# Moving activation-part and weight DMAs from the sync queue to the scalar queue, writing one key row block with ScalarE copies instead of a DMA, and dropping the padding rows for unused expert blocks

A Trainium2 kernel in raw Bass, reviewed for correctness before it was run.

## The reference

~~~python
import numpy as np
import jax
import jax.numpy as jnp
def _softmax(x, axis=-1):
    return jax.nn.softmax(x, axis=axis)
def _gelu(x):
    return jax.nn.gelu(x, approximate=True)
def _silu(x):
    return jax.nn.silu(x)
def _sigmoid(x):
    return jax.nn.sigmoid(x)
def _layernorm(x, axis=-1, eps=1e-05):
    m = jnp.mean(x, axis=axis, keepdims=True)
    v = jnp.var(x, axis=axis, keepdims=True)
    return (x - m) / jnp.sqrt(v + eps)
def _scatter_add(tgt, idx, src, axis=0):
    return tgt.at[idx].add(src)
def _segment_sum(src, seg, n):
    return jax.ops.segment_sum(src, seg, n)
kernel_name = 'mk_prb_d1_jaxref_r8_8be2cf'
def setup_inputs(seed: int=0):
    np.random.seed(seed)
    _w = jnp.asarray
    def _L0_attn_setup():
        import jax, jax.numpy as jnp
        import numpy as np
        N_EMBD = 128
        N_HEAD = 16
        HEAD_DIM = N_EMBD // N_HEAD
        KV_RANK = 32
        Q_RANK = 64
        ROPE_DIM = 32
        B, T = (2, 256)
        EPS = 1e-06
        def _rope_tables(T, dim):
            inv_freq = 1.0 / 10000.0 ** (np.arange(0, dim, 2, dtype=np.float32) / dim)
            t = np.arange(T, dtype=np.float32)
            freqs = np.outer(t, inv_freq)
            emb = np.concatenate([freqs, freqs], -1)
            return (jnp.asarray(np.cos(emb)), jnp.asarray(np.sin(emb)))
        def _apply_rope(x, cos, sin):
            d2 = x.shape[-1] // 2
            x1, x2 = (x[..., :d2], x[..., d2:])
            rot = jnp.concatenate([-x2, x1], axis=-1)
            return x * cos[None, None, :, :] + rot * sin[None, None, :, :]
        key = jax.random.key(seed)
        ks = jax.random.split(key, 10)
        def w(k, fan_in, fan_out):
            return jax.random.normal(k, (fan_in, fan_out), dtype=jnp.float32) * fan_in ** (-0.5)
        return {'x': jax.random.normal(ks[0], (B, T, N_EMBD), dtype=jnp.float32), 'W_kv': w(ks[1], N_EMBD, KV_RANK), 'g_kv': jnp.ones((KV_RANK,), dtype=jnp.float32), 'W_kdec': w(ks[2], KV_RANK, N_HEAD * HEAD_DIM), 'W_vdec': w(ks[3], KV_RANK, N_HEAD * HEAD_DIM), 'W_q': w(ks[4], N_EMBD, Q_RANK), 'W_qdec': w(ks[5], Q_RANK, N_HEAD * HEAD_DIM), 'W_krope': w(ks[6], N_EMBD, N_HEAD * ROPE_DIM), 'W_qrope': w(ks[7], Q_RANK, N_HEAD * ROPE_DIM), 'W_o': w(ks[8], N_HEAD * HEAD_DIM, N_EMBD)}
    _L0_attn_in = _L0_attn_setup()
    def _L0_ffn_setup():
        import jax, jax.numpy as jnp
        import numpy as np
        B, S, H = (2, 256, 128)
        F = 512
        E = 8
        TOP_K = 2
        SHARED_SCALE = 0.1
        EPS = 1e-09
        def _moe_forward(x3, Wg, W1, b1, W2, b2, Ws1, bs1, Ws2, bs2):
            b, s, h = x3.shape
            x = x3.reshape(-1, h)
            T = x.shape[0]
            logits = x @ Wg
            probs = jax.nn.softmax(logits, axis=-1)
            vals, idx = jax.lax.top_k(probs, TOP_K)
            weights = vals / (jnp.sum(vals, axis=-1, keepdims=True) + EPS)
            cw = jnp.zeros((T, E), dtype=x.dtype).at[jnp.arange(T)[:, None], idx].set(weights)
            hpre = jnp.einsum('th,ehf->tef', x, W1) + b1
            act = jax.nn.silu(hpre)
            y = jnp.einsum('tef,efh->teh', act, W2) + b2
            out = jnp.einsum('te,teh->th', cw, y)
            shared = jax.nn.silu(x @ Ws1 + bs1) @ Ws2 + bs2
            out = out + SHARED_SCALE * shared
            return out.reshape(b, s, h)
        key = jax.random.key(seed)
        ks = jax.random.split(key, 10)
        sc = 0.02
        return {'hidden_states': jax.random.normal(ks[0], (B, S, H), dtype=jnp.float32), 'Wg': jax.random.normal(ks[1], (H, E), dtype=jnp.float32) * sc, 'W1': jax.random.normal(ks[2], (E, H, F), dtype=jnp.float32) * sc, 'b1': jnp.zeros((E, F), dtype=jnp.float32), 'W2': jax.random.normal(ks[3], (E, F, H), dtype=jnp.float32) * sc, 'b2': jnp.zeros((E, H), dtype=jnp.float32), 'Ws1': jax.random.normal(ks[4], (H, F), dtype=jnp.float32) * sc, 'bs1': jnp.zeros((F,), dtype=jnp.float32), 'Ws2': jax.random.normal(ks[5], (F, H), dtype=jnp.float32) * sc, 'bs2': jnp.zeros((H,), dtype=jnp.float32)}
    _L0_ffn_in = _L0_ffn_setup()
    _d = {'L0_attn_x': _L0_attn_in['x'], 'L0_attn_W_kv': _L0_attn_in['W_kv'], 'L0_attn_g_kv': _L0_attn_in['g_kv'], 'L0_attn_W_kdec': _L0_attn_in['W_kdec'], 'L0_attn_W_vdec': _L0_attn_in['W_vdec'], 'L0_attn_W_q': _L0_attn_in['W_q'], 'L0_attn_W_qdec': _L0_attn_in['W_qdec'], 'L0_attn_W_krope': _L0_attn_in['W_krope'], 'L0_attn_W_qrope': _L0_attn_in['W_qrope'], 'L0_attn_W_o': _L0_attn_in['W_o'], 'L0_ffn_Wg': _L0_ffn_in['Wg'], 'L0_ffn_W1': _L0_ffn_in['W1'], 'L0_ffn_b1': _L0_ffn_in['b1'], 'L0_ffn_W2': _L0_ffn_in['W2'], 'L0_ffn_b2': _L0_ffn_in['b2'], 'L0_ffn_Ws1': _L0_ffn_in['Ws1'], 'L0_ffn_bs1': _L0_ffn_in['bs1'], 'L0_ffn_Ws2': _L0_ffn_in['Ws2'], 'L0_ffn_bs2': _L0_ffn_in['bs2']}
    _x0 = _d['L0_attn_x']
    _d['L0_attn_x'] = jax.random.normal(jax.random.fold_in(jax.random.key(seed), 1), (16, 256, 128), dtype=_x0.dtype)
    del _x0
    return _d
def reference(L0_attn_x, L0_attn_W_kv, L0_attn_g_kv, L0_attn_W_kdec, L0_attn_W_vdec, L0_attn_W_q, L0_attn_W_qdec, L0_attn_W_krope, L0_attn_W_qrope, L0_attn_W_o, L0_ffn_Wg, L0_ffn_W1, L0_ffn_b1, L0_ffn_W2, L0_ffn_b2, L0_ffn_Ws1, L0_ffn_bs1, L0_ffn_Ws2, L0_ffn_bs2):
    def _L0_attn_ref(x, W_kv, g_kv, W_kdec, W_vdec, W_q, W_qdec, W_krope, W_qrope, W_o):
        import jax, jax.numpy as jnp
        import numpy as np
        N_EMBD = 128
        N_HEAD = 16
        HEAD_DIM = N_EMBD // N_HEAD
        KV_RANK = 32
        Q_RANK = 64
        ROPE_DIM = 32
        B, T = (2, 256)
        EPS = 1e-06
        def _rope_tables(T, dim):
            inv_freq = 1.0 / 10000.0 ** (np.arange(0, dim, 2, dtype=np.float32) / dim)
            t = np.arange(T, dtype=np.float32)
            freqs = np.outer(t, inv_freq)
            emb = np.concatenate([freqs, freqs], -1)
            return (jnp.asarray(np.cos(emb)), jnp.asarray(np.sin(emb)))
        def _apply_rope(x, cos, sin):
            d2 = x.shape[-1] // 2
            x1, x2 = (x[..., :d2], x[..., d2:])
            rot = jnp.concatenate([-x2, x1], axis=-1)
            return x * cos[None, None, :, :] + rot * sin[None, None, :, :]
        Bx, Tx, C = x.shape
        kv_c = x @ W_kv
        kv_c = kv_c * jax.lax.rsqrt(jnp.mean(kv_c * kv_c, axis=-1, keepdims=True) + EPS) * g_kv
        q_c = x @ W_q
        def heads(y, d):
            return y.reshape(Bx, Tx, N_HEAD, d).transpose(0, 2, 1, 3)
        k_content = heads(kv_c @ W_kdec, HEAD_DIM)
        v = heads(kv_c @ W_vdec, HEAD_DIM)
        q_content = heads(q_c @ W_qdec, HEAD_DIM)
        k_rope = heads(x @ W_krope, ROPE_DIM)
        q_rope = heads(q_c @ W_qrope, ROPE_DIM)
        cos, sin = _rope_tables(Tx, ROPE_DIM)
        q_rope = _apply_rope(q_rope, cos, sin)
        k_rope = _apply_rope(k_rope, cos, sin)
        q = jnp.concatenate([q_content, q_rope], axis=-1)
        k = jnp.concatenate([k_content, k_rope], axis=-1)
        scale = 1.0 / jnp.sqrt(jnp.float32(q.shape[-1]))
        scores = jnp.einsum('bhqd,bhkd->bhqk', q, k) * scale
        causal = jnp.tril(jnp.ones((Tx, Tx), dtype=bool))
        scores = jnp.where(causal[None, None], scores, jnp.float32(-jnp.inf))
        attn = jax.nn.softmax(scores, axis=-1)
        out = jnp.einsum('bhqk,bhkd->bhqd', attn, v)
        out = out.transpose(0, 2, 1, 3).reshape(Bx, Tx, N_HEAD * HEAD_DIM)
        return out @ W_o
    def _L0_ffn_ref(hidden_states, Wg, W1, b1, W2, b2, Ws1, bs1, Ws2, bs2):
        import jax, jax.numpy as jnp
        import numpy as np
        B, S, H = (2, 256, 128)
        F = 512
        E = 8
        TOP_K = 2
        SHARED_SCALE = 0.1
        EPS = 1e-09
        def _moe_forward(x3, Wg, W1, b1, W2, b2, Ws1, bs1, Ws2, bs2):
            b, s, h = x3.shape
            x = x3.reshape(-1, h)
            T = x.shape[0]
            logits = x @ Wg
            probs = jax.nn.softmax(logits, axis=-1)
            vals, idx = jax.lax.top_k(probs, TOP_K)
            weights = vals / (jnp.sum(vals, axis=-1, keepdims=True) + EPS)
            cw = jnp.zeros((T, E), dtype=x.dtype).at[jnp.arange(T)[:, None], idx].set(weights)
            hpre = jnp.einsum('th,ehf->tef', x, W1) + b1
            act = jax.nn.silu(hpre)
            y = jnp.einsum('tef,efh->teh', act, W2) + b2
            out = jnp.einsum('te,teh->th', cw, y)
            shared = jax.nn.silu(x @ Ws1 + bs1) @ Ws2 + bs2
            out = out + SHARED_SCALE * shared
            return out.reshape(b, s, h)
        return _moe_forward(hidden_states, Wg, W1, b1, W2, b2, Ws1, bs1, Ws2, bs2)
    x = L0_attn_x
    xn = _layernorm(x, axis=-1)
    x = x + _L0_attn_ref(xn, L0_attn_W_kv, L0_attn_g_kv, L0_attn_W_kdec, L0_attn_W_vdec, L0_attn_W_q, L0_attn_W_qdec, L0_attn_W_krope, L0_attn_W_qrope, L0_attn_W_o) + _L0_ffn_ref(xn, L0_ffn_Wg, L0_ffn_W1, L0_ffn_b1, L0_ffn_W2, L0_ffn_b2, L0_ffn_Ws1, L0_ffn_bs1, L0_ffn_Ws2, L0_ffn_bs2)
    return x
_drawn_inputs = setup_inputs
def setup_inputs(seed=0):
    import zlib
    import numpy as np
    out = dict(_drawn_inputs(seed))
    spreads = {'L0_attn_g_kv': (1.0, 0.2),
     'L0_ffn_b1': (0.0, 0.504),
     'L0_ffn_b2': (0.0, 0.1),
     'L0_ffn_bs1': (0.0, 0.8),
     'L0_ffn_bs2': (0.0, 0.8)}
    factors = {'L0_ffn_Ws1': 8.0, 'L0_ffn_Ws2': 8.0}
    for name, (base, spread) in spreads.items():
        noise = np.random.default_rng([zlib.crc32(name.encode()), seed]).standard_normal(out[name].shape)
        drawn = base * np.exp(spread * noise) if base else spread * noise
        out[name] = jnp.asarray(drawn.astype(out[name].dtype))
    for name, factor in factors.items():
        out[name] = (out[name] * factor).astype(out[name].dtype)
    return out
~~~

## The kernel before

This version passed the check below.

Parts that the change does not touch are left out, as marked.

~~~python
import math
from contextlib import ExitStack
import concourse.bass as bass
from concourse import mybir
F32 = mybir.dt.float32
F32R = mybir.dt.float32r
BF16 = mybir.dt.bfloat16
I32 = mybir.dt.int32
U32 = mybir.dt.uint32
ALU = mybir.AluOpType
ACT = mybir.ActivationFunctionType
AX = mybir.AxisListType
P = 128
B, T, C = 16, 256, 128
NT = T // P
TILES = B * NT
H, DC, DR = 16, 8, 32
D = DC + DR
HD = H * DC
RKV, RQ = 32, 64
E, F = 8, 512
FC = F // P
NE = E + 1
SCALE = float(D) ** -0.5
NEG = -1.0e30
KQ = 3 * D
KK = KQ + 2
GH = H // 2
PG = 4
VW = 32
V_SLOTS, P_SLOTS = 3, 8
SMW = RKV + RQ + E
LN_EPS, RMS_EPS, TOP_EPS = 1e-5, 1e-6, 1e-9
SMALL_STEPS = 9
STACK_STEPS = 3
INIT = 1 + 1 + 2
HEADS_OF = (range(0, 6), range(6, 11), range(11, 16))
TG = H // 3 + 1
HP = 3 * TG
STEPS = H
SHIFT = 6
MAX_AT = 9
ORDERS = (("q", 0), ("q", 1), ("k", 0), ("k", 1))
PROJ_AT = {4: 0, 7: 1, 10: 2, 13: 3}
PIECE_AT = {5: (0, 0), 6: (0, 1), 8: (1, 0), 9: (1, 1), 11: (2, 0), 12: (2, 1), 14: (3, 0), 15: (3, 1)}
ROPED_AT = {7: (2, 0), 10: (2, 1), 13: (2, 2), 0: (1, 3)}
TURNED_AT = {9: (2, 0, 0), 10: (2, 0, 1), 12: (2, 1, 0), 13: (2, 1, 1), 15: (2, 2, 0), 0: (1, 2, 1),
             2: (1, 3, 0), 3: (1, 3, 1)}
PART_AT = {1: (0, 0), 9: (0, 1)}
MROWS_AT = {3: (0, 0), 11: (0, 1)}
PV_AT = {12: (0, 0), 15: (0, 1), 4: (1, 2), 7: (1, 3)}
READ_AT = {0: (1, 0), 8: (1, 1)}
BACK_AT = {1: (1, 0), 9: (1, 1)}
NORMED_AT = {2: (1, 0), 10: (1, 1)}
TURN_STEP, PUT_STEP, WO_STEP, ADD_STEP = 11, 12, 13, 14
NORM_STEP, XN_STEP, XT_STEP, XL_STEP, SM_STEP, SUM_STEP, SMALL_STEP, QK_STEP = 3, 12, 14, 15, 0, 1, 2, 3
BIAS_STEP = 6
ROUTE_AT = {3: 0, 4: 1, 7: 2, 10: 3, 12: 4, 13: 5, 14: 6}
EXP_STEP, POS_STEP = 3, 13
PIECE_STEP = 4
SPLIT_AT = {8: 0, 11: 1}
SCATTER_AT = (3, 5, 7, 10)
PROJ_UNITS = 4 * NT
def units_at(s):
    units = [(1, ("m", s - MAX_AT)) if s >= MAX_AT else (0, ("m", s - MAX_AT + H))]
    if s in MROWS_AT:
        ahead, half = MROWS_AT[s]
        units.append((ahead, ("n", half)))
    if s in TURNED_AT:
        ahead, order, half = TURNED_AT[s]
        units.append((ahead, ("t", order, half)))
# ... lines 72 to 76 left out
B_BANKS = 3
UNIT_NO = {}
# ... lines 79 to 83 left out
UNIT_AT = {k: unit for unit, k in UNIT_NO.items()}
FREE_NO = {k: sum(UNIT_AT[i][1][0] in "mt" for i in range(k % B_BANKS, k + 1, B_BANKS)) for k in UNIT_AT}
def bank_of(k):
    return k % B_BANKS
SLOTS = 4 * P
NB = (2 * TILES * P - E) // SLOTS + E
CHUNKS = TILES // 4
PASSES = [("s", 0), ("s", 1)] + [("r", i) for i in range(NB)] + [("s", c) for c in range(2, CHUNKS)]
NP = len(PASSES)
CAP = TILES * P + SLOTS
FULL = 2 * TILES * P // SLOTS
ROWS = E * CAP + (NB - FULL) * SLOTS
FILLS = E + NB - FULL
GT = 8
GROUPS = TILES // GT
SEGS = GROUPS * E
READY = [2 * GT * P * (q + 1) // SLOTS + E - 1 for q in range(GROUPS)]
ADD_AT = {17: ((0, 0),), 18: ((0, 1),), 19: ((1, 0),), 20: ((1, 1),), 21: ((2, 0),), 22: ((2, 1),), 23: ((3, 0),),
          24: ((3, 1),), 25: ((4, 0), (4, 1)), 26: ((5, 0),), 27: ((5, 1),), 28: ((6, 0),), 29: ((6, 1),),
          30: ((7, 0), (7, 1))}
STORE_AT = {19: 0, 21: 1, 27: 2, 28: 3, 29: 4, 30: 5}
TABLE = 2 * GT * E * E // 2
W_TURN = 0
X_AT = (0, 2, 8, 16, 24, 32)
LIST_AT = {(14, 5): 0, (14, 6): 1, (14, 8): 2, (14, 9): 3, (14, 12): 4, (14, 14): 5, (15, 11): 7, (15, 13): 8,
# ... lines 109 to 115 left out
class Chain:
    def __init__(self, eng, sem, b, per_batch):
        self.eng, self.sem, self.b, self.per, self.n = eng, sem, b, per_batch, 0
    def add(self, ins):
        self.n += 1
        ins.then_inc(self.sem, 1)
        return self.n
    def need(self, n=None):
        self.eng.wait_ge(self.sem, self.b * self.per + (self.n if n is None else n))
def build(nc, x, W_kv, g_kv, W_kdec, W_vdec, W_q, W_qdec, W_krope, W_qrope, W_o,
          Wg, W1, b1, W2, b2, Ws1, bs1, Ws2, bs2, rope, out):
    x_d = x.rearrange("b (j p) c -> p (b j) c", p=P)
    out_d = out.rearrange("b (j p) c -> p (b j) c", p=P)
    parts_d = nc.dram_tensor("xn_parts", (P, 2, B * T), F32R).ap()
    rows_d = nc.dram_tensor("expert_rows", (ROWS, C), F32).ap()
    outs_d = nc.dram_tensor("expert_outs", (NB * SLOTS, C), F32).ap()
    w_d = nc.dram_tensor("weight_parts", (NE, P, 2, 2 * F), F32R).ap()
    with ExitStack() as ctx:
        def sb(name, shape, dt):
            return ctx.enter_context(nc.sbuf_tensor(name, shape, dt))
        def sem(name):
            return ctx.enter_context(nc.semaphore(name))
# ... lines 138 to 156 left out
        QK = sb("QK", [P, 2, 2, H, T], F32R)
# ... lines 158 to 240 left out
        banks = [ctx.enter_context(nc.psum_tensor(f"bank{i}", [P, 512], F32)) for i in range(8)]
        B_PS, ST_PS, PV_PS = (banks[2], banks[3], banks[7]), banks[4:6], banks[6]
        N_X = len(X_AT) - 1
# ... lines 244 to 270 left out
        s_smT = sem("small_stacks_turned")
        s_afill = sem("small_bank_filled")
        s_pfill = sem("projection_bank_filled")
        s_pfree = [sem(f"projection_bank{i}_free") for i in range(2)]
        s_bfill = sem("stack_bank_filled")
        s_bfree = [sem(f"stack_bank{i}_free") for i in range(B_BANKS)]
        s_rot = sem("heads_rotated")
        s_v = sem("values_ready")
        s_hi = sem("heads_high_ready")
        s_rk = {s: [sem(f"heads_{s}{i}_stacked") for i in range(3)] for s in ("q0", "q1", "k")}
        s_ones = sem("ones_rows_set")
        s_nm = sem("parted_max_ready")
        s_mT = sem("max_rows_ready")
        s_mrow = [sem(f"max_rows{i}_placed") for i in range(2)]
        s_st = sem("scores_done")
        s_exp = sem("probs_ready")
        s_pv = sem("head_values_done")
        s_ev = sem("group_values_read")
        s_bk = sem("group_values_turned")
# ... lines 290 to 334 left out
        WB_LOADS = 4
# ... lines 336 to 338 left out
        def group_at(b):
            return (b - 1) // 4 if b >= 1 and b % 4 == 1 and b < B else None
        def weights_at(b):
            return b - W_TURN if 0 <= b - W_TURN < NE else None
        def first_of(m):
# ... lines 344 to 350 left out
        def is_shared(m):
            return 0 <= m < NP and PASSES[m][0] == "s"
        def stored_before(b, par):
            return 8 * (b - par)
        def scores_of(b, s):
            return (b, s - SHIFT) if s >= SHIFT else (b - 1, s - SHIFT + H)
        def scattered_at(b, s):
            if 2 <= b < 14 and s in SCATTER_AT:
                return (b - 2) // 4, ((b - 2) % 4 * len(SCATTER_AT) + SCATTER_AT.index(s),)
            if b in (14, 15) and s % 2 == 0:
                return GROUPS - 1, ((b - 14) * 8 + s // 2,)
            return None, ()
        def raw_no(beta, order, half):
            return 8 * beta + 2 * order + half
        def parts_of(beta, side):
            if side == "k":
                return hs[:, 1, :, :], ls[:, 1, :, :]
            return (hs_odd[:, :, :], ls_odd[:, :, :]) if beta % 2 else (hs[:, 0, :, :], ls[:, 0, :, :])
        def stacked(beta, side):
            return (s_rk["k"], 16 * 3 * (beta + 1)) if side == "k" else (s_rk[f"q{beta % 2}"], 16 * 3 * (beta // 2 + 1))
        def side_of(order):
            return ORDERS[order][0]
        @block.sync
        def _(sp):
            sp.dma_start(xres[:, 0:X_AT[1], :], x_d[:, 0:X_AT[1], :]).then_inc(s_x[0], 16)
            sp.dma_start(raw_sm[:, 0:RKV], W_kv).then_inc(s_wm, 16)
            sp.dma_start(raw_sm[:, RKV:RKV + RQ], W_q).then_inc(s_wm, 16)
            sp.dma_start(raw_sm[:, RKV + RQ:SMW], Wg).then_inc(s_wm, 16)
            sp.dma_start(raw_kr, W_krope).then_inc(s_wk, 16)
# ... lines 380 to 384 left out
            sp.dma_start(sins[:, :, :], rope_v[:, :, D:D + DR]).then_inc(s_wr, 16)
            sp.dma_start(wo[:, :], W_o).then_inc(s_wr, 16)
            for n in range(1, N_X):
                at = slice(X_AT[n], X_AT[n + 1])
                sp.dma_start(xres[:, at, :], x_d[:, at, :]).then_inc(s_x[n], 16)
            sp.dma_start(braw[0:E * FC, :], b1.rearrange("e (c p) -> (e c) p", p=P)).then_inc(s_wb, 16)
            sp.dma_start(braw[E * FC:NE * FC, :], bs1.rearrange("(c p) -> c p", p=P)).then_inc(s_wb, 16)
            sp.dma_start(braw[NE * FC:NE * FC + E, :], b2).then_inc(s_wb, 16)
            sp.dma_start(braw[NE * FC + E:NE * FC + NE, :], bs2.rearrange("(a h) -> a h", a=1)).then_inc(s_wb, 16)
            def load_raw(e):
                w1_src = W1[e] if e < E else Ws1
                w2_src = W2[e] if e < E else Ws2
                at_least(sp, s_wlo, 2 * e)
                sp.dma_start(w_raw[:, 0:F], w1_src).then_inc(s_wl, 16)
                sp.dma_start(w_raw[:, F:2 * F].rearrange("p (c h) -> p c h", c=FC),
                             w2_src.rearrange("(c p) h -> p c h", p=P)).then_inc(s_wl, 16)
            load_raw(0)
            def restack(beta, side, i):
                n, heads = "qk".index(side), HEADS_OF[i]
                k = UNIT_NO[beta, ("t", 2 * n + 1, 1)]
                at_least(sp, s_st, (beta - 2) * H + heads[-1] + 1)
                high, low = parts_of(beta, side)
                rows_of = ((0, high), (1, high), (2, low)) if side == "q" else ((0, high), (2, high), (1, low))
                for row, part in rows_of:
                    if i == 0 and row == rows_of[0][0]:
                        sp.wait_ge(s_hi, raw_no(beta, 2 * n + 1, 1) + 1)
                    if i == 0 and row == rows_of[2][0]:
                        sp.wait_ge(s_bfree[bank_of(k)], FREE_NO[k])
                    sp.dma_start(QK[row * D:(row + 1) * D, beta % 2, n, heads[0]:heads[-1] + 1, :].bitcast(F32),
                                 part[i * D:(i + 1) * D, 0:len(heads), :].bitcast(F32)).then_inc(stacked(beta, side)[0][i], 16)
            def turn(b, par):
                if known(b + 2):
                    sp.wait_ge(s_xh, b + 3)
                    sp.wait_ge(s_xl, b + 3)
                    sp.dma_start(parts_d[:, :, (b + 2) * T:(b + 3) * T].bitcast(F32),
                                 xhl[:, par, :, :].bitcast(F32)).then_inc(s_xst[par], 16)
                if known(b + 1):
                    if b == -1:
                        sp.wait_ge(s_ones, 32)
                    restack(b + 1, "k", 0)
                    restack(b + 1, "k", 1)
                    restack(b + 1, "q", 2)
                    restack(b + 1, "k", 2)
                e = weights_at(b)
                if e is not None:
                    sp.wait_ge(s_whi, 2 * (e + 1))
                    sp.wait_ge(s_wlo, 2 * (e + 1))
                    for part in range(2):
                        sp.dma_start(w_d[e, :, part, :].bitcast(F32), w_split[part][:, :].bitcast(F32)).then_inc(s_wst, 16)
                    if e + 1 < NE:
                        load_raw(e + 1)
                if known(b + 2):
                    for i in range(2):
                        restack(b + 2, "q", i)
            run_turns(turn)
            for i in range(2):
                sp.wait_ge(s_xst[i], 8 * B)
            sp.wait_ge(s_wst, 2 * 16 * NE)
            for i in range(3):
                sp.wait_ge(s_rk["k"][i], 16 * 3 * B)
                for n in range(2):
                    sp.wait_ge(s_rk[f"q{n}"][i], 16 * 3 * (B // 2))
            sp.wait_ge(s_pfill, B * PROJ_UNITS)
            sp.dma_start(ws1.bitcast(F32), w_d[E, :, 0, :].bitcast(F32)).then_inc(s_ws, 16)
            sp.dma_start(ws2.bitcast(F32), w_d[E, :, 1, :].bitcast(F32)).then_inc(s_ws, 16)
            def load_chunk(m):
                if not is_shared(m):
                    return
                c = PASSES[m][1]
                sp.dma_start(xT[m % 2].bitcast(F32), parts_d[:, :, c * SLOTS:(c + 1) * SLOTS].bitcast(F32)).then_inc(s_xc[c % 2], 16)
            def load_rows(r):
                if r < NB:
                    row = sp.value_load(block_row[0:1, r:r + 1], min_val=0, max_val=ROWS - SLOTS)
                    sp.dma_start(xb[r % 2], rows_d[bass.ds(row, SLOTS), :].rearrange("(p i) c -> p i c", i=4)).then_inc(s_xb[r % 2], 16)
            def load_weights(r, part):
                if r < NB:
                    e = sp.value_load(block_e[0:1, r:r + 1], min_val=0, max_val=E - 1)
                    src = w_d[bass.ds(e, 1), :, part, :].rearrange("a p c -> (a p) c").bitcast(F32)
                    to, landed = ((wb1, s_w1), (wb2, s_w2))[part]
                    sp.dma_start(to[r % 2][:, :].bitcast(F32), src).then_inc(landed[r % 2], 16)
            load_chunk(0)
            load_chunk(1)
            sp.wait_ge(s_free, 1)
            sp.wait_ge(s_zero, 1)
            for i in range(FILLS):
                at = sp.value_load(fill_row[0:1, i:i + 1], min_val=0, max_val=ROWS - SLOTS) if i < E else \
                    E * CAP + (i - E) * SLOTS
                sp.dma_start(rows_d[bass.ds(at, SLOTS), :].rearrange("(p i) c -> p i c", i=4),
                             zeros.unsqueeze(1).to_broadcast([P, 4, C])).then_inc(s_fill, 16)
            for q in range(GROUPS):
                sp.wait_ge(s_sc[q], 16 * 2 * GT)
            sp.wait_ge(s_tab, 1)
            sp.wait_ge(s_fill, 16 * FILLS)
            for r in range(2):
                load_rows(r)
                load_weights(r, 0)
                load_weights(r, 1)
            def after_hidden(m):
                if m < NP:
                    sp.wait_ge(s_l1, (m + 1) * FC)
                    if is_routed(m):
                        load_weights(PASSES[m][1] + 2, 0)
                    load_chunk(m + 2)
            def after_turn(m):
# ... lines 489 to 517 left out
        def _(pool):
# ... lines 519 to 522 left out
            nc.gpsimd.memset(every[:, :], 1.0).then_inc(s_const, 1)
            nc.gpsimd.iota(steps_i[:, :], pattern=[[1, SEGS + 1]], base=0, channel_multiplier=0).then_inc(s_const, 1)
            pool.wait_ge(s_const, 6)
            nc.gpsimd.affine_select(out=ident_raw, in_=ident_raw, compare_op=ALU.not_equal, fill=1.0,
# ... lines 527 to 590 left out
            def split_weights(e, part):
                raw, high = w_raw[:, part * F:(part + 1) * F], w_split[part][:, 0:F]
                if part == 0:
                    pool.wait_ge(s_wl, 32 * (e + 1))
                    at_least(pool, s_wst, 32 * e)
                nc.gpsimd.tensor_tensor(high, raw, unit[:, 0:1].to_broadcast([P, F]), ALU.mult).then_inc(s_whi, 1)
                pool.wait_ge(s_whi, 2 * e + part + 1)
                nc.gpsimd.tensor_tensor(w_split[part][:, F:2 * F], raw, high, ALU.subtract).then_inc(s_wlo, 1)
            def turn(b, par):
                for s in range(STEPS):
                    if s in PART_AT:
# ... lines 602 to 624 left out
                    for pick in picks:
# ... lines 626 to 628 left out
                        if q == GROUPS - 1:
                            bb, h = scores_of(b, s)
                            pool.wait_ge(s_st, bb * H + h + 1)
                        nc.gpsimd.indirect_dma_start(
                            out=rows_d, out_offset=bass.IndirectOffsetOnAxis(ap=place_of[:, t, k:k + 1], axis=0),
                            in_=xn[:, t, :], in_offset=None).then_inc(s_sc[q], 16)
            run_turns(turn)
            pool.wait_ge(s_pv, H // PG * B)
# ... lines 637 to 652 left out
        def _(sc):
# ... lines 654 to 659 left out
            sc.wait_ge(s_const, 10)
            act_f(identr[:, :], ident_raw, ACT.Copy).then_inc(s_cast, 1)
            act_f(identb[:, :], ident_raw, ACT.Copy).then_inc(s_cast, 1)
            def send_ones():
                sc.wait_ge(s_pre, 5)
                for n in range(2):
                    sc.dma_start(QK[KQ:KK, n, 1, :, :].bitcast(F32),
                                 mT[0:2, 0, :].bitcast(F32).unsqueeze(1).to_broadcast([2, H, T])).then_inc(s_ones, 16)
            def part_heads(beta, order, half):
                side, j = ORDERS[order]
                k = UNIT_NO[beta, ("t", order, half)]
                ps = B_PS[bank_of(k)][0:KQ, 0:TG // 2 * P].rearrange("p (g t) -> p g t", t=P)
                sc.wait_ge(s_bfill, k + 1)
                landed, count = stacked(beta - 2 if side == "q" else beta - 1, side)
                for i in range(3):
                    at_least(sc, landed[i], count)
                act_f(parts_of(beta, side)[0][0:KQ, half * TG // 2:(half + 1) * TG // 2, j * P:(j + 1) * P], ps,
                      ACT.Copy).then_inc(s_hi, 1)
            def put_max(beta, half):
                k = UNIT_NO[beta, ("n", half)]
                sc.wait_ge(s_bfill, k + 1)
                at_least(sc, s_mrow[half], 16 * beta)
                if beta == 0:
                    sc.wait_ge(s_ones, 32)
                act_f(mT[:, half, :], B_PS[bank_of(k)][0:2 * GH, 0:T], ACT.Copy).then_inc(s_mT, 1)
                sc.wait_ge(s_mT, 2 * beta + half + 1)
                sc.dma_start(QK[KQ:KK, beta % 2, 0, half * GH:(half + 1) * GH, :].bitcast(F32),
                             mT[:, half, :].bitcast(F32)).then_inc(s_mrow[half], 16)
            def turn(b, par):
                for s in range(STEPS):
                    bb, h = scores_of(b, s)
                    if known(bb):
                        n = bb * H + h
                        sc.wait_ge(s_st, n + 1)
                        at_least(sc, s_pv, n // PG - 1)
                        act_f(prob[:, h % P_SLOTS, :], ST_PS[h % 2][:, P:4 * P], ACT.Exp, scale=SCALE).then_inc(s_exp, 1)
                    if s in READ_AT:
                        back, pair = READ_AT[s]
                        bb = b - back
                        if known(bb):
                            sc.wait_ge(s_pv, 4 * bb + 2 * pair + 2)
                            at_least(sc, s_bk, 2 * bb + pair)
                            act_f(heads_out[:, :], PV_PS[:, :], ACT.Copy).then_inc(s_ev, 1)
                    if s == PUT_STEP and known(b - 1):
                        k = UNIT_NO[b - 1, ("o",)]
                        sc.wait_ge(s_bfill, k + 1)
                        act_f(oT[:, :], B_PS[bank_of(k)][:, 0:T], ACT.Copy).then_inc(s_oT, 1)
                    if b == -2 and s == BIAS_STEP:
                        sc.wait_ge(s_biasT, 1)
                        act_f(bias[:, 0:NE * FC + E], banks[5][:, 0:NE * FC + E], ACT.Copy).then_inc(s_bias, 1)
                        act_f(bias[:, NE * FC + E:], banks[5][:, NE * FC + E:NE * FC + NE], ACT.Copy, scale=0.1)\
                            .then_inc(s_bias, 1)
# ... lines 712 to 716 left out
                    if known(b + 2) and s in PROJ_AT and side_of(PROJ_AT[s]) == "k":
# ... lines 718 to 723 left out
                        act_f(vaug[:, (b + 2) % V_SLOTS, j, :, 0:DC],
                              banks[0][:, HD:2 * HD].rearrange("p (h d) -> p h d", h=H), ACT.Copy).then_inc(s_v, 1)
                        sc.wait_ge(s_bfill, UNIT_NO[b + 2, ("t", order - 2, 1)] + 1)
                        act_f(r[j][:, 0:H, 0:DC], banks[0][:, 0:HD].rearrange("p (h d) -> p h d", h=H),
                              ACT.Copy).then_inc(s_pfree[0], 1)
                    if known(b + 3) and s == XT_STEP:
                        sc.wait_ge(s_afill, (b + 3) * 3 + 1)
                        at_least(sc, s_xst[(par + 1) % 2], stored_before(b + 3, (par + 1) % 2))
                        at_least(sc, s_pfill, (b + 2) * PROJ_UNITS)
                        act_f(xhl[:, (par + 1) % 2, 0, :], banks[0][:, 0:T], ACT.Copy).then_inc(s_xh, 1)
                        if b == -3:
                            send_ones()
                    if known(b + 2) and s == SM_STEP:
                        sc.wait_ge(s_afill, (b + 2) * 3 + 2)
                        at_least(sc, s_small, 2 * (b + 2))
                        act_f(smt[:, :, :], banks[1][:, :].rearrange("p (j c) -> p j c", j=NT)[:, :, 0:SMW],
                              ACT.Copy).then_inc(s_smh, 1)
                    if known(b + 2) and s == QK_STEP:
                        sc.wait_ge(s_afill, (b + 2) * 3 + 3)
                        at_least(sc, s_pfill, (b + 2) * PROJ_UNITS)
                        act_f(qsT[:, :, :], banks[0][:, 0:T].rearrange("p (j t) -> p j t", j=NT),
                              ACT.Copy).then_inc(s_smT, 1)
                        act_f(ksT[:, :, :], banks[0][0:3 * RKV, T:2 * T].rearrange("p (j t) -> p j t", j=NT),
                              ACT.Copy).then_inc(s_smT, 1)
                    if group_at(b) is not None and s == EXP_STEP:
                        sc.wait_ge(s_rt, group_at(b) + 1)
                        act_f(pr[:, :, :], pr[:, :, :], ACT.Exp).then_inc(s_exr, 1)
            run_turns(turn)
            def block_high(m):
                if not is_routed(m):
                    return
                sc.wait_ge(s_xt, PASSES[m][1] + 1)
                at_least(sc, s_l1, (m - 1) * FC)
                act_f(xT[m % 2][:, 0, :], banks[6][:, :], ACT.Copy).then_inc(s_xth, 1)
            def bias_of(m, c):
                kind, i = PASSES[m]
# ... lines 760 to 763 left out
            def activate(m):
                if m >= NP:
                    return
                for c in range(FC):
                    sc.wait_ge(s_l1, m * FC + c + 1)
                    at_least(sc, s_alo, (m - 1) * FC + c + 1)
                    act_f(act[c], banks[c][:, :], ACT.Silu, bias=bias_of(m, c)).then_inc(s_act[c], 1)
                    for d in ((), (0,), (1,), ())[c]:
                        if d == 0:
                            at_least(sc, s_l2, m - 1)
                        sc.wait_ge(s_act[d], m + 1)
                        act_f(aparts[:, m % 2, 0, d, :], act[d], ACT.Copy).then_inc(s_ahi[d], 1)
            def add_bias(m):
                sc.wait_ge(s_l2, m + 1)
# ... lines 778 to 789 left out
        def _(dve):
            V = nc.vector
# ... lines 792 to 842 left out
            def normalise(b, steps):
# ... lines 844 to 856 left out
                steps.need()
                V.tensor_scalar(rstd[:, :], mv[:, :, 1], LN_EPS, None, ALU.add).then_inc(s_var, 1)
            def small_products(b, steps):
                low = banks[1][:, :].rearrange("p (j c) -> p j c", j=NT)
# ... lines 861 to 872 left out
            def rotate(beta, order, piece):
# ... lines 874 to 886 left out
                else:
# ... lines 888 to 891 left out
                    else:
                        turned(ps, slice(0, H), j, 1)
            def turned(ps, heads, j, bank):
                hh, n = DR // 2, heads.stop - heads.start
                V.tensor_tensor(t2[j][:, heads, 0:hh], ps[:, :, hh:DR],
# ... lines 897 to 907 left out
            def take_low(beta, order, half):
# ... lines 909 to 911 left out
                at = (slice(0, KQ), slice(half * TG // 2, (half + 1) * TG // 2), slice(j * P, (j + 1) * P))
                dve.wait_ge(s_hi, raw_no(beta, order, half) + 1)
                V.tensor_tensor(low[at], B_PS[bank_of(k)][0:KQ, 0:TG // 2 * P].rearrange("p (g t) -> p g t", t=P), high[at],
                                ALU.subtract).then_inc(s_bfree[bank_of(k)], 1)
            def pair_max(beta, half):
                heads = slice(half * GH, (half + 1) * GH)
                for i in range(B_BANKS):
                    last = max(UNIT_NO[beta, ("m", h)] for h in range(half * GH, (half + 1) * GH)
                               if bank_of(UNIT_NO[beta, ("m", h)]) == i)
                    dve.wait_ge(s_bfree[i], FREE_NO[last])
                V.tensor_tensor(mx[:, 3, heads], mx[:, 0, heads], mx[:, 1, heads], ALU.max).then_inc(c_b, 1)
            router_steps = Chain(dve, c_rt, 0, 0)
            def router(q, part):
# ... lines 925 to 959 left out
                elif part == 4:
# ... lines 961 to 966 left out
                    steps.need()
                    V.tensor_tensor(carry[:, q + 1, :], carry[:, q, :], count[:, :], ALU.add).then_inc(s_sel, 1)
                elif part == 5:
                    steps.add(V.tensor_tensor(prod[:, :, :, :], is2[:, :, :, :], twice(pr[:, :, :]), ALU.mult))
# ... lines 971 to 999 left out
            def list_blocks(part):
# ... lines 1001 to 1013 left out
                by_e = lambda t: t.rearrange("p q e -> p e q")
                over = lambda t: t.unsqueeze(1).to_broadcast([P, 2 * TILES, SEGS])
                steps.need()
                if part == 0:
                    dve.wait_ge(s_idx, GROUPS)
                    for q in range(GROUPS - 1):
                        dve.wait_ge(s_sc[q], 16 * 2 * GT)
                    steps.add(V.tensor_scalar(steps_c, seg_no[:, 0:E], float(SLOTS), None, ALU.mult))
                    steps.need()
                    steps.add(V.memset(upto[:, 0, :], 0.0))
                    steps.add(V.memset(shift[:, SEGS:SEGS + 1], float(E * CAP - FULL * SLOTS)))
                    steps.add(V.tensor_tensor(deep, found.unsqueeze(3).to_broadcast([P, GROUPS, E, E]),
                                              steps_c.unsqueeze(1).unsqueeze(1).to_broadcast([P, GROUPS, E, E]), ALU.is_gt))
                    steps.add(V.tensor_tensor(last, found[:, GROUPS - 1, :], ebase[:, :], ALU.add))
                    steps.add(V.tensor_copy(place, place_of[:, :, :].rearrange("p t k -> p (t k)")))
                    steps.need()
                    steps.add(V.tensor_reduce(upto[:, 1:GROUPS + 1, :], deep, AX.X, ALU.add))
                    V.tensor_copy(fill_row[:, :], last).then_inc(s_free, 1)
                elif part == 1:
                    steps.add(V.tensor_tensor(size, upto[:, 1:GROUPS + 1, :], upto[:, 0:GROUPS, :], ALU.subtract))
# ... lines 1034 to 1044 left out
                elif part == 2:
# ... lines 1046 to 1048 left out
                    steps.need()
                    steps.add(V.tensor_reduce(seg, sel[:, :, 0:SEGS], AX.X, ALU.add))
                elif part == 3:
                    steps.add(V.tensor_tensor(sel, by_block(seg, SEGS + 1), each(seg_no[:, :], SEGS + 1), ALU.is_equal))
                    steps.need()
                    steps.add(V.tensor_tensor(val, sel, each(expert_no[:, :], SEGS + 1), ALU.mult))
                elif part == 4:
                    steps.add(V.tensor_tensor(sel, sel, each(shift, SEGS + 1), ALU.mult))
                    steps.add(V.tensor_reduce(no, val, AX.X, ALU.add))
                    steps.need()
                    steps.add(V.tensor_reduce(row, sel, AX.X, ALU.add))
                elif part == 5:
                    steps.add(V.tensor_copy(block_e[:, :], no))
                    steps.add(V.scalar_tensor_tensor(out=row, in0=block_no, scalar=float(SLOTS), in1=row,
                                                     op0=ALU.mult, op1=ALU.add))
                    steps.add(V.tensor_tensor(chosen, by_block(no, E), each(seg_no[:, 0:E], E), ALU.is_equal))
                    steps.need()
                    V.tensor_copy(block_row[:, :], row).then_inc(s_tab, 1)
                elif part == 6:
                    steps.add(V.tensor_tensor(parts, chosen.unsqueeze(2).to_broadcast([P, NB, FC, E]),
                                              bias[:, 0:E * FC].rearrange("p (e c) -> p c e", c=FC).unsqueeze(1)
                                              .to_broadcast([P, NB, FC, E]), ALU.mult))
                    steps.add(V.tensor_tensor(second, chosen, each(bias[:, NE * FC:NE * FC + E], E), ALU.mult))
                    steps.need()
                    dve.wait_ge(s_sc[GROUPS - 1], 16 * 2 * GT)
# ... lines 1074 to 1095 left out
            small = {b: Chain(dve, c_a, b, SMALL_STEPS) for b in range(B)}
            def turn(b, par):
                for s in range(STEPS):
                    if group_at(b) is not None and ROUTE_AT.get(s) == len(ROUTE_AT) - 1:
# ... lines 1100 to 1107 left out
                    if known(b + 3) and s == XL_STEP:
                        dve.wait_ge(s_xh, b + 4)
                        V.tensor_tensor(xhl[:, (par + 1) % 2, 1, :], banks[0][:, 0:T], xhl[:, (par + 1) % 2, 0, :],
                                        ALU.subtract).then_inc(s_xl, 1)
                    if s in NORMED_AT:
                        back, pair = NORMED_AT[s]
# ... lines 1114 to 1132 left out
                    if known(b - 1) and s == ADD_STEP:
# ... lines 1134 to 1136 left out
                        V.tensor_tensor(xres[:, at, :], B_PS[bank_of(k)][:, 0:T].rearrange("p (j c) -> p j c", j=NT),
                                        xres[:, at, :], ALU.add).then_inc(s_acc, 1)
                    if known(b + 2):
                        if s == SUM_STEP:
# ... lines 1141 to 1167 left out
            def activation_low(m):
                if m >= NP:
                    return
                for c in range(FC):
                    high = aparts[:, m % 2, 0, c, :]
                    if c >= 2:
                        dve.wait_ge(s_act[c], m + 1)
                        at_least(dve, s_l2, m - 1)
                        V.tensor_copy(high, act[c]).then_inc(s_ahi[c], 1)
                    dve.wait_ge(s_ahi[c], m + 1)
                    V.tensor_tensor(aparts[:, m % 2, 1, c, :], act[c], high, ALU.subtract).then_inc(s_alo, 1)
            def read_out(m):
                dve.wait_ge(s_tr, m + 1)
# ... lines 1181 to 1214 left out
        def _(pe):
            mm = nc.tensor.matmul
            pe.wait_ge(s_const, 10)
            pe.wait_ge(s_cast, 2)
            def head_scores(b, h, par):
                ps, n = ST_PS[h % 2], b * H + h
                q, k = QK[0:KK, par, 0, h, :], QK[0:KK, par, 1, h, :]
                if h % GH == 0:
                    pe.wait_ge(s_mrow[h // GH], 16 * (b + 1))
                at_least(pe, s_exp, n - 1)
                mm(ps[:, P:T], k[:, P:T], q[:, P:T], start=True, stop=False, skip_group_check=True)
                mm(ps[:, T:2 * T], k[:, 0:P], q, start=False, stop=False, skip_group_check=True)
                diag = ps[:, P:3 * P].rearrange("p (a c) -> p a c", a=2)
                mm(diag, mask_qk[:, :], identb[:, :].unsqueeze(1).to_broadcast([P, 2, P]), start=False, stop=True,
                   skip_group_check=True).then_inc(s_st, 1)
            def group_values(b, g):
                ps = PV_PS[:, :].rearrange("p (j g t) -> p j g t", j=NT, g=2)[:, :, g % 2, :]
# ... lines 1232 to 1288 left out
                    ins = nc.tensor.transpose(B_PS[bank_of(k)][0:KQ, g * P:(g + 1) * P], rows[:, at:at + KQ], ident[:, :])
                ins.then_inc(s_bfill, 1)
            def scores_for_max(beta, h):
                k, par = UNIT_NO[beta, ("m", h)], beta % 2
                ps = B_PS[bank_of(k)]
                q, kk = QK[0:KQ, par, 0, h, :], QK[0:KQ, par, 1, h, :]
                for i, heads in enumerate(HEADS_OF):
                    if h == heads[0]:
                        for side in "qk":
                            landed, count = stacked(beta, side)
                            pe.wait_ge(landed[i], count)
                bank_free(k)
                mm(ps[:, 0:T], q[:, P:T], kk, start=True, stop=False, skip_group_check=True)
                mm(ps[:, T:T + P], q[:, 0:P], kk[:, 0:P], start=False, stop=False, skip_group_check=True)
                diag = ps[:, P:3 * P].rearrange("p (a c) -> p a c", a=2)
                mm(diag, identb[:, :], mask_qk[:, :].unsqueeze(1).to_broadcast([P, 2, P]), start=False, stop=True,
                   skip_group_check=True).then_inc(s_bfill, 1)
            def turn_maxima(beta, half):
                k = UNIT_NO[beta, ("n", half)]
                pe.wait_ge(s_nm, 2 * beta + half + 1)
# ... lines 1309 to 1312 left out
                ins.then_inc(s_bfill, 1)
            def project(b, order, par):
                side, j = ORDERS[order]
                k0 = b * 4 + order
# ... lines 1317 to 1340 left out
            def values_and_projection(b, s):
# ... lines 1342 to 1349 left out
                if b == B and s == ADD_STEP:
# ... lines 1351 to 1356 left out
                    hidden(0)
            def turn(b, par):
                for s in range(STEPS):
                    bb, h = scores_of(b, s)
# ... lines 1361 to 1379 left out
                    if known(b + 2):
                        if s == SM_STEP:
                            pe.wait_ge(s_xl, b + 3)
                            if b == -2:
                                pe.wait_ge(s_wsplit["small"], 1)
# ... lines 1385 to 1485 left out
_INS = ['L0_attn_x', 'L0_attn_W_kv', 'L0_attn_g_kv', 'L0_attn_W_kdec', 'L0_attn_W_vdec', 'L0_attn_W_q',
# ... lines 1487 to 1493 left out
def kernel(**inputs):
# ... lines 1495 to 1499 left out
    for name in _INS:
        a = np.ascontiguousarray(inputs[name])
        arrays[f"in_{name}"] = a
        args.append(nc.dram_tensor(f"in_{name}", a.shape, mybir.dt.from_np(a.dtype), kind="ExternalInput").ap())
    table = rope_table(np)
    arrays["in_rope"] = table
    args.append(nc.dram_tensor("in_rope", table.shape, F32, kind="ExternalInput").ap())
    args.append(nc.dram_tensor("out", (B, T, C), F32, kind="ExternalOutput").ap())
# ... lines 1508 to 1511 left out
~~~

## The change

The change takes load off the sync queue. The scalar queue now stores the split activations and expert weights and loads later raw weights at fixed steps of a turn. The first key row block of heads 0 to 5 is copied into `QK` by ScalarE, tracked by `s_kd`, so that restack needs one DMA fewer per batch. Unused expert blocks now read row 0 instead of separately zeroed padding, so only eight fills remain, and these wait until the last max rows have been placed.

~~~diff
--- before.py
+++ after.py
@@ -58,8 +58,11 @@
 ROUTE_AT = {3: 0, 4: 1, 7: 2, 10: 3, 12: 4, 13: 5, 14: 6}
 EXP_STEP, POS_STEP = 3, 13
 PIECE_STEP = 4
 SPLIT_AT = {8: 0, 11: 1}
+W_STORE_AT = {12: 0, 15: 1}
+W_LOAD_AT = {13: (0, 0), 1: (1, 1)}
+SEND_STEP = 4
 SCATTER_AT = (3, 5, 7, 10)
 PROJ_UNITS = 4 * NT
 def units_at(s):
     units = [(1, ("m", s - MAX_AT)) if s >= MAX_AT else (0, ("m", s - MAX_AT + H))]
@@ -90,11 +93,9 @@
 CHUNKS = TILES // 4
 PASSES = [("s", 0), ("s", 1)] + [("r", i) for i in range(NB)] + [("s", c) for c in range(2, CHUNKS)]
 NP = len(PASSES)
 CAP = TILES * P + SLOTS
-FULL = 2 * TILES * P // SLOTS
-ROWS = E * CAP + (NB - FULL) * SLOTS
-FILLS = E + NB - FULL
+ROWS = E * CAP
 GT = 8
 GROUPS = TILES // GT
 SEGS = GROUPS * E
 READY = [2 * GT * P * (q + 1) // SLOTS + E - 1 for q in range(GROUPS)]
@@ -276,8 +277,9 @@
         s_bfree = [sem(f"stack_bank{i}_free") for i in range(B_BANKS)]
         s_rot = sem("heads_rotated")
         s_v = sem("values_ready")
         s_hi = sem("heads_high_ready")
+        s_kd = sem("keys_high_put")
         s_rk = {s: [sem(f"heads_{s}{i}_stacked") for i in range(3)] for s in ("q0", "q1", "k")}
         s_ones = sem("ones_rows_set")
         s_nm = sem("parted_max_ready")
         s_mT = sem("max_rows_ready")
@@ -365,10 +367,12 @@
         def parts_of(beta, side):
             if side == "k":
                 return hs[:, 1, :, :], ls[:, 1, :, :]
             return (hs_odd[:, :, :], ls_odd[:, :, :]) if beta % 2 else (hs[:, 0, :, :], ls[:, 0, :, :])
-        def stacked(beta, side):
-            return (s_rk["k"], 16 * 3 * (beta + 1)) if side == "k" else (s_rk[f"q{beta % 2}"], 16 * 3 * (beta // 2 + 1))
+        def stacked(beta, side, i):
+            if side == "k":
+                return s_rk["k"][i], 16 * (3 if i else 2) * (beta + 1)
+            return s_rk[f"q{beta % 2}"][i], 16 * 3 * (beta // 2 + 1)
         def side_of(order):
             return ORDERS[order][0]
         @block.sync
         def _(sp):
@@ -390,59 +394,42 @@
             sp.dma_start(braw[0:E * FC, :], b1.rearrange("e (c p) -> (e c) p", p=P)).then_inc(s_wb, 16)
             sp.dma_start(braw[E * FC:NE * FC, :], bs1.rearrange("(c p) -> c p", p=P)).then_inc(s_wb, 16)
             sp.dma_start(braw[NE * FC:NE * FC + E, :], b2).then_inc(s_wb, 16)
             sp.dma_start(braw[NE * FC + E:NE * FC + NE, :], bs2.rearrange("(a h) -> a h", a=1)).then_inc(s_wb, 16)
-            def load_raw(e):
-                w1_src = W1[e] if e < E else Ws1
-                w2_src = W2[e] if e < E else Ws2
-                at_least(sp, s_wlo, 2 * e)
-                sp.dma_start(w_raw[:, 0:F], w1_src).then_inc(s_wl, 16)
-                sp.dma_start(w_raw[:, F:2 * F].rearrange("p (c h) -> p c h", c=FC),
-                             w2_src.rearrange("(c p) h -> p c h", p=P)).then_inc(s_wl, 16)
-            load_raw(0)
+            sp.dma_start(w_raw[:, 0:F], W1[0]).then_inc(s_wl, 16)
+            sp.dma_start(w_raw[:, F:2 * F].rearrange("p (c h) -> p c h", c=FC),
+                         W2[0].rearrange("(c p) h -> p c h", p=P)).then_inc(s_wl, 16)
             def restack(beta, side, i):
                 n, heads = "qk".index(side), HEADS_OF[i]
                 k = UNIT_NO[beta, ("t", 2 * n + 1, 1)]
                 at_least(sp, s_st, (beta - 2) * H + heads[-1] + 1)
                 high, low = parts_of(beta, side)
-                rows_of = ((0, high), (1, high), (2, low)) if side == "q" else ((0, high), (2, high), (1, low))
-                for row, part in rows_of:
-                    if i == 0 and row == rows_of[0][0]:
-                        sp.wait_ge(s_hi, raw_no(beta, 2 * n + 1, 1) + 1)
-                    if i == 0 and row == rows_of[2][0]:
+                rows_of = {"q": (0, 1, 2), "k": (0, 2, 1) if i else (2, 1)}[side]
+                if i == 0:
+                    sp.wait_ge(s_hi, raw_no(beta, 2 * n + 1, 1) + 1)
+                for row in rows_of:
+                    if i == 0 and row == rows_of[-1]:
                         sp.wait_ge(s_bfree[bank_of(k)], FREE_NO[k])
+                    part = low if row == rows_of[-1] else high
                     sp.dma_start(QK[row * D:(row + 1) * D, beta % 2, n, heads[0]:heads[-1] + 1, :].bitcast(F32),
-                                 part[i * D:(i + 1) * D, 0:len(heads), :].bitcast(F32)).then_inc(stacked(beta, side)[0][i], 16)
+                                 part[i * D:(i + 1) * D, 0:len(heads), :].bitcast(F32)).then_inc(stacked(beta, side, i)[0], 16)
             def turn(b, par):
-                if known(b + 2):
-                    sp.wait_ge(s_xh, b + 3)
-                    sp.wait_ge(s_xl, b + 3)
-                    sp.dma_start(parts_d[:, :, (b + 2) * T:(b + 3) * T].bitcast(F32),
-                                 xhl[:, par, :, :].bitcast(F32)).then_inc(s_xst[par], 16)
                 if known(b + 1):
                     if b == -1:
                         sp.wait_ge(s_ones, 32)
                     restack(b + 1, "k", 0)
                     restack(b + 1, "k", 1)
                     restack(b + 1, "q", 2)
                     restack(b + 1, "k", 2)
-                e = weights_at(b)
-                if e is not None:
-                    sp.wait_ge(s_whi, 2 * (e + 1))
-                    sp.wait_ge(s_wlo, 2 * (e + 1))
-                    for part in range(2):
-                        sp.dma_start(w_d[e, :, part, :].bitcast(F32), w_split[part][:, :].bitcast(F32)).then_inc(s_wst, 16)
-                    if e + 1 < NE:
-                        load_raw(e + 1)
                 if known(b + 2):
                     for i in range(2):
                         restack(b + 2, "q", i)
             run_turns(turn)
             for i in range(2):
                 sp.wait_ge(s_xst[i], 8 * B)
             sp.wait_ge(s_wst, 2 * 16 * NE)
             for i in range(3):
-                sp.wait_ge(s_rk["k"][i], 16 * 3 * B)
+                sp.wait_ge(*stacked(B - 1, "k", i))
                 for n in range(2):
                     sp.wait_ge(s_rk[f"q{n}"][i], 16 * 3 * (B // 2))
             sp.wait_ge(s_pfill, B * PROJ_UNITS)
             sp.dma_start(ws1.bitcast(F32), w_d[E, :, 0, :].bitcast(F32)).then_inc(s_ws, 16)
@@ -465,17 +452,17 @@
             load_chunk(0)
             load_chunk(1)
             sp.wait_ge(s_free, 1)
             sp.wait_ge(s_zero, 1)
-            for i in range(FILLS):
-                at = sp.value_load(fill_row[0:1, i:i + 1], min_val=0, max_val=ROWS - SLOTS) if i < E else \
-                    E * CAP + (i - E) * SLOTS
+            sp.wait_ge(s_mrow[1], 16 * B)
+            for i in range(E):
+                at = sp.value_load(fill_row[0:1, i:i + 1], min_val=0, max_val=ROWS - SLOTS)
                 sp.dma_start(rows_d[bass.ds(at, SLOTS), :].rearrange("(p i) c -> p i c", i=4),
                              zeros.unsqueeze(1).to_broadcast([P, 4, C])).then_inc(s_fill, 16)
             for q in range(GROUPS):
                 sp.wait_ge(s_sc[q], 16 * 2 * GT)
             sp.wait_ge(s_tab, 1)
-            sp.wait_ge(s_fill, 16 * FILLS)
+            sp.wait_ge(s_fill, 16 * E)
             for r in range(2):
                 load_rows(r)
                 load_weights(r, 0)
                 load_weights(r, 1)
@@ -669,13 +656,33 @@
                 side, j = ORDERS[order]
                 k = UNIT_NO[beta, ("t", order, half)]
                 ps = B_PS[bank_of(k)][0:KQ, 0:TG // 2 * P].rearrange("p (g t) -> p g t", t=P)
                 sc.wait_ge(s_bfill, k + 1)
-                landed, count = stacked(beta - 2 if side == "q" else beta - 1, side)
                 for i in range(3):
-                    at_least(sc, landed[i], count)
+                    at_least(sc, *stacked(beta - 2 if side == "q" else beta - 1, side, i))
                 act_f(parts_of(beta, side)[0][0:KQ, half * TG // 2:(half + 1) * TG // 2, j * P:(j + 1) * P], ps,
                       ACT.Copy).then_inc(s_hi, 1)
+                if side == "k":
+                    heads = slice(half * TG // 2, (half + 1) * TG // 2)
+                    at_least(sc, s_st, (beta - 2) * H + HEADS_OF[0][-1] + 1)
+                    sc.wait_ge(s_hi, raw_no(beta, order, half) + 1)
+                    act_f(QK[0:D, beta % 2, 1, heads, j * P:(j + 1) * P], hs[0:D, 1, heads, j * P:(j + 1) * P],
+                          ACT.Copy).then_inc(s_kd, 1)
+            def store_weights(e, part):
+                sc.wait_ge(s_whi, 2 * e + part + 1)
+                sc.wait_ge(s_wlo, 2 * e + part + 1)
+                sc.dma_start(w_d[e, :, part, :].bitcast(F32), w_split[part][:, :].bitcast(F32)).then_inc(s_wst, 16)
+            def load_weights(e, part):
+                sc.wait_ge(s_wlo, 2 * e - 1 + part)
+                if part == 0:
+                    sc.dma_start(w_raw[:, 0:F], W1[e] if e < E else Ws1).then_inc(s_wl, 16)
+                else:
+                    sc.dma_start(w_raw[:, F:2 * F].rearrange("p (c h) -> p c h", c=FC),
+                                 (W2[e] if e < E else Ws2).rearrange("(c p) h -> p c h", p=P)).then_inc(s_wl, 16)
+            def send_parts(b, par):
+                sc.wait_ge(s_xh, b + 1)
+                sc.wait_ge(s_xl, b + 1)
+                sc.dma_start(parts_d[:, :, b * T:(b + 1) * T].bitcast(F32), xhl[:, par, :, :].bitcast(F32)).then_inc(s_xst[par], 16)
             def put_max(beta, half):
                 k = UNIT_NO[beta, ("n", half)]
                 sc.wait_ge(s_bfill, k + 1)
                 at_least(sc, s_mrow[half], 16 * beta)
@@ -744,8 +751,18 @@
                         act_f(qsT[:, :, :], banks[0][:, 0:T].rearrange("p (j t) -> p j t", j=NT),
                               ACT.Copy).then_inc(s_smT, 1)
                         act_f(ksT[:, :, :], banks[0][0:3 * RKV, T:2 * T].rearrange("p (j t) -> p j t", j=NT),
                               ACT.Copy).then_inc(s_smT, 1)
+                    if known(b + 2) and s == SEND_STEP:
+                        send_parts(b + 2, par)
+                    e = weights_at(b)
+                    if e is not None and s in W_STORE_AT:
+                        store_weights(e, W_STORE_AT[s])
+                    if s in W_LOAD_AT:
+                        back, part = W_LOAD_AT[s]
+                        e = weights_at(b - back)
+                        if e is not None and e + 1 < NE:
+                            load_weights(e + 1, part)
                     if group_at(b) is not None and s == EXP_STEP:
                         sc.wait_ge(s_rt, group_at(b) + 1)
                         act_f(pr[:, :, :], pr[:, :, :], ACT.Exp).then_inc(s_exr, 1)
             run_turns(turn)
@@ -1020,9 +1037,9 @@
                         dve.wait_ge(s_sc[q], 16 * 2 * GT)
                     steps.add(V.tensor_scalar(steps_c, seg_no[:, 0:E], float(SLOTS), None, ALU.mult))
                     steps.need()
                     steps.add(V.memset(upto[:, 0, :], 0.0))
-                    steps.add(V.memset(shift[:, SEGS:SEGS + 1], float(E * CAP - FULL * SLOTS)))
+                    steps.add(V.memset(shift[:, SEGS:SEGS + 1], 0.0))
                     steps.add(V.tensor_tensor(deep, found.unsqueeze(3).to_broadcast([P, GROUPS, E, E]),
                                               steps_c.unsqueeze(1).unsqueeze(1).to_broadcast([P, GROUPS, E, E]), ALU.is_gt))
                     steps.add(V.tensor_tensor(last, found[:, GROUPS - 1, :], ebase[:, :], ALU.add))
                     steps.add(V.tensor_copy(place, place_of[:, :, :].rearrange("p t k -> p (t k)")))
@@ -1054,13 +1071,15 @@
                     steps.add(V.tensor_tensor(val, sel, each(expert_no[:, :], SEGS + 1), ALU.mult))
                 elif part == 4:
                     steps.add(V.tensor_tensor(sel, sel, each(shift, SEGS + 1), ALU.mult))
                     steps.add(V.tensor_reduce(no, val, AX.X, ALU.add))
+                    steps.add(V.scalar_tensor_tensor(out=seg, in0=seg, scalar=float(SEGS), in1=block_no, op0=ALU.is_lt,
+                                                     op1=ALU.mult))
                     steps.need()
                     steps.add(V.tensor_reduce(row, sel, AX.X, ALU.add))
                 elif part == 5:
                     steps.add(V.tensor_copy(block_e[:, :], no))
-                    steps.add(V.scalar_tensor_tensor(out=row, in0=block_no, scalar=float(SLOTS), in1=row,
+                    steps.add(V.scalar_tensor_tensor(out=row, in0=seg, scalar=float(SLOTS), in1=row,
                                                      op0=ALU.mult, op1=ALU.add))
                     steps.add(V.tensor_tensor(chosen, by_block(no, E), each(seg_no[:, 0:E], E), ALU.is_equal))
                     steps.need()
                     V.tensor_copy(block_row[:, :], row).then_inc(s_tab, 1)
@@ -1294,10 +1313,11 @@
                 q, kk = QK[0:KQ, par, 0, h, :], QK[0:KQ, par, 1, h, :]
                 for i, heads in enumerate(HEADS_OF):
                     if h == heads[0]:
                         for side in "qk":
-                            landed, count = stacked(beta, side)
-                            pe.wait_ge(landed[i], count)
+                            pe.wait_ge(*stacked(beta, side, i))
+                if h == 0:
+                    pe.wait_ge(s_kd, 4 * (beta + 1))
                 bank_free(k)
                 mm(ps[:, 0:T], q[:, P:T], kk, start=True, stop=False, skip_group_check=True)
                 mm(ps[:, T:T + P], q[:, 0:P], kk[:, 0:P], start=False, stop=False, skip_group_check=True)
                 diag = ps[:, P:3 * P].rearrange("p (a c) -> p a c", a=2)
~~~

## The check

The check is the build for the chip, then a run in the instruction-level simulator with its race detector on. The run must end, and the outputs must be finite and agree with the reference within bounds. The ways it can end:

A. it passes
B. a data race: two accesses to the same memory (SBUF, PSUM or DRAM) that nothing orders, a PSUM bank conflict among them
C. a semaphore race: a wait that different increments can meet, or an increment or clear that is not ordered with a wait and can change what the wait sees
D. deadlock or hang: instructions wait on each other for ever, whether the build finds the cycle, the simulator stops, or the run times out
E. NaN or inf turns up in an output or on the way
F. wrong values: finite, but they differ from the reference by more than the check allows
G. a read of memory that was never written or still holds another tile's data, or an access out of bounds
H. the build refuses the kernel: no space, an operand or instruction that the hardware rules do not allow, or a check of the builder such as low-precision accumulation
I. the chip stops the program with an error

## The review, before the run

**Key copy into `QK`.**
- Head group 0 is heads 0 to 5. The halves cover heads 0:3 and 3:6 and `j` covers both time halves, so four copies fill exactly what the removed DMA wrote.
- The read of `hs` follows its write through `sc.wait_ge(s_hi, raw_no(beta, order, half) + 1)`. The VectorE skill page on same-engine read-after-write shows why in-order issue alone should not be trusted.
- The overwrite of batch `beta-2` waits for `(beta - 2) * H + 6` scores, the last reader of heads 0 to 5. The earlier max products precede those scores on PE.
- PE waits `s_kd >= 4 * (beta + 1)` at head 0. Heads 1 to 5 and `head_scores` follow in PE order.
- ScalarE issues the four copies at turn `beta-2` step 15 and turn `beta-1` steps 0, 2 and 3. PE needs them at turn `beta-1` step 9.

**Stack counts.** For "k", `i == 0` now has two DMAs, rows 2 and 1, counting `32 * (beta + 1)`. The other groups keep 48. The visible users `restack`, `part_heads`, `scores_for_max` and the closing sync waits all use the new signature. In every list the low part is last, and in group 0 it waits on `s_bfree`. Initial negative batches give count 0.

**Weights.**
- Load (e,0) is at turn e-1 step 13 and load (e,1) at turn e step 1. Pool splits at steps 8 and 11; stores follow at 12 and 15.
- Loads wait `s_wlo` at `2e-1` and `2e`, after Pool's last read of each half of `w_raw`.
- Pool waits `s_wl >= 32 * (e + 1)`, which needs both full increments. The next load cannot start before that wait passes. Counting to the full 16 per DMA agrees with the DMA skill page.
- Pool's `s_wst >= 32 * e` covers both stores before `w_split` is reused. The final count is 2·16·9 = 288, as sync expects. No wait points forward in the turn order.

**Activation parts.** `send_parts(b + 2, par)` at step 4 waits for both halves, which were finished at steps 14 and 15 of the previous turn. Parity agrees, because b and b+2 share it. `stored_before` still guards reuse, and each semaphore ends at 128. The sync waits on `s_xh` and `s_xl` are gone, but `s_xst` carries that order.

**Block table.** NB is 23 and at least 16 blocks are used. `(seg < SEGS) * block_no` zeroes the offset of unused blocks, and `shift[SEGS]` is 0, so their row is 0. Rows 0 to 511 of expert 0 are covered by scattered tokens plus its 512-row zero fill. Loads wait for every `s_sc` and for `s_fill >= 16 * E`. `steps.need()` separates the write of `seg` from its reads. The results of unused blocks should never be gathered.

**Fills.** The added `s_mrow[1] >= 16 * B` is reached by `put_max(15, 1)` at turn 15. That step needs nothing sync issues afterwards, so no cycle appears.

**Least trusted place.** It is the closing sync sequence. It waits for the stack DMAs and then loads `ws1`, `ws2` and two chunks. If any of these four overlays `hs[0:40, 1, 3:6, 128:256]`, the last `s_kd` copy (batch 15, order 3, half 1) is unordered with that load.
- Sync knows `s_hi` from before that copy, and `s_st >= 224`. That score needs only exponential 221, from step 3 and ahead of the copy.
- No `s_kd` wait stands there. `s_mrow[1]` comes after these loads and protects only later ones.
- The earlier key copies are ordered by the last `s_hi`.
- The overlay definitions are not shown. An overlay using only the first two thirds of `hs`, or `ls` and the odd buffers, is safe.

A smaller doubt is whether `seg` shares storage with `no` or `row` in the hidden table views.

**Numerics.** Copying an F32R high part to F32R keeps its value. The shapes are [40, 3, 128] on both sides.

Chances: A 0.56, B 0.28, C 0.02, D 0.05, E 0.01, F 0.04, G 0.02, H 0.02, I 0.00.

Forecast: A

## The result

The version passed the check. It also gave the right result on a Trainium2 chip.

## Why

The run passed with the race detector on, and no conflict was reported. No run with a part left out is shown, so the slips below were not run.

**Key rows written by ScalarE.** The removed DMA moved `hs[0:40, 1, 0:6, :]` to `QK[0:40, beta % 2, 1, 0:6, :]`. The four `act_f` copies cover heads 0:3 and 3:6 for both values of `j`, on the same partitions.
- The read of `hs` waits for its own writer: `sc.wait_ge(s_hi, raw_no(beta, order, half) + 1)`.
- The overwrite of batch `beta - 2` waits for that batch's first six scores, on `s_st`.
- PE takes `pe.wait_ge(s_kd, 4 * (beta + 1))` at head 0. The other max products and `head_scores` follow in PE's order.
- Without the `s_kd` line, no printed wait of PE would count these copies, for the stack semaphores no longer do. What order remained would rest on later ScalarE increments, such as the last `s_hi` for the first three copies and `s_exp` from batch 1 on.

**Stack counts.** For keys, group 0 now gets two DMAs per batch, and `16 * (3 if i else 2) * (beta + 1)` says so. At the end that is 512 for group 0 and 768 for groups 1 and 2. The closing wait became `sp.wait_ge(*stacked(B - 1, "k", i))`. Left at `16 * 3 * B`, it would have asked for 768 of a semaphore that stops at 512, and sync would have hung.

**Raw and split weights.** ScalarE loads part 0 of expert e at turn e-1 step 13, behind `s_wlo >= 2e - 1`, and part 1 at turn e step 1, behind `s_wlo >= 2e`.
- Each wait is met only when Pool has finished with that half of the previous expert's `w_raw`.
- Pool's `pool.wait_ge(s_wl, 32 * (e + 1))` needs both loads in full. No later load can add to `s_wl` first, because the next one waits for Pool's subtraction, which follows that wait.
- Stores at steps 12 and 15 follow the splits at 8 and 11. `s_wst >= 32 * e` guards `w_split`, and the total of 288 is what sync awaits before it reads `w_d`.

**Activation parts.** `send_parts` waits for `s_xh` and `s_xl`. Reuse of `xhl` waits for `stored_before`. Each `s_xst` ends at 128, which is `8 * B`. The readers of `parts_d` already waited on this semaphore and not on queue order, so the move to another queue leaves their order intact.

**Expert blocks.** Up to 7 of the 23 blocks are unused. For them `seg` is not below 32, so the masked block number is 0. `shift[SEGS]` is 0 too, so the row is 0.
- Rows 0 to 511 are all written: expert 0's c tokens fill rows 0 to c-1, and the zero fill covers c to c+511.
- `load_rows` comes after every `s_sc` wait and after `s_fill >= 16 * E`.
- With the old shift kept, an unused block would start at 36864 - 8192 = 28672. That is row 1024 of expert 6, which need not have been written.
- The highest fill start is 7 · 4608 + 4096 = 36352, exactly `ROWS - SLOTS`.

**Fills and `s_mrow`.** Sixteen batches give `s_mrow[1]` 256, which is `16 * B`. The last increment needs stacks that sync issued before it reached that wait, so there is no cycle.

**Not settled.** No printed wait places the last key copy (batch 15, order 3, half 1) before the loads of `ws1`, `ws2` and the two chunks. The pass says that no conflict was reported. It does not show whether the buffers are disjoint there or an order in the lines left out covers it. The steps at which ScalarE calls `part_heads` are read from `TURNED_AT`, since the call itself is left out. What the wait on `s_mrow[1]` protects is not visible either.

## On a chip

A simulator pass alone leaves open real timing. The Trainium skill's VectorE page reports stale same-engine reads on trn2 where no semaphore stands between, and the code's wait on `s_hi` before the key copy closes that case. This version also gave the right result on a chip; how far that covers other timings is not shown.

## The review in hindsight

The forecast of A was right. The deciding steps were the recount of the stack semaphores, including the closing waits, and the `s_wlo`/`s_wl`/`s_wst` cycle traced through Pool and ScalarE. The finding that an unused block's row is 0 and that rows 0 to 511 are always written closed the third change.

The place named as least trusted, the loads of `ws1`, `ws2` and two chunks against the last key copy, did not fail. The reasoning there was sound on the printed lines: `s_hi` rises before that copy, and `s_st >= 224` needs no exponential after 221. The review also said what would make it safe. The run does not tell which layout or order did so, so the 0.28 for B was a fair reserve.

One small looseness: the steps at which ScalarE issues the four copies are stated as fact, although they are inferred from `TURNED_AT`.

## What to carry to other kernels

When a DMA moves to another queue, or is replaced by an engine's write, list every wait that stood for its increments, the closing ones included, and recount each total. For a move between queues, check that every reader of the destination and every later writer of the source or destination waits for the full count of the completion semaphore, directly or through an increment that follows another engine's wait for it; the Trainium skill's DMA page says that sharing a queue or engine does not order two DMAs. When unused work is redirected to a dummy address, show that every byte there is written before the read in every case, and that both terms of the address reach the intended value.
